# A change to a kernel

A Trainium2 kernel in raw Bass. Each change is traced through the code before it is run; then its result is given, and at the end why.

## The inputs

The reference program's inputs, by name, type and shape:

~~~text
x: float32 [10000, 512]
src: int32 [10000]
dst: int32 [10000]
L0_gnn_W1: float32 [512, 512]
L0_gnn_b1: float32 [512]
L0_gnn_W2: float32 [512, 512]
L0_gnn_b2: float32 [512]
L1_gnn_eps: float32 []
L1_gnn_W1: float32 [512, 512]
L1_gnn_b1: float32 [512]
L1_gnn_W2: float32 [512, 512]
L1_gnn_b2: float32 [512]
L1_gnn_gamma: float32 [512]
L1_gnn_beta: float32 [512]
L2_gnn_W_self: float32 [512, 512]
L2_gnn_b_self: float32 [512]
L2_gnn_W_neigh: float32 [512, 512]
L2_gnn_b_neigh: float32 [512]
L2_gnn_ln_gamma: float32 [512]
L2_gnn_ln_beta: float32 [512]
L3_gnn_W: float32 [512, 1024]
L3_gnn_b: float32 [512]
~~~

## The kernel

This version passes the check below. Parts that the changes do not touch are left out, as marked.

~~~python
from contextlib import ExitStack, contextmanager
import concourse.bass as bass
from concourse import mybir
P = 128
D = 512
C = D // P
EXT = 520
SCALE, BIAS = D, D + 1
SEL = P + 4
SAME, CONT, OPEN, LASTKEY = P, P + 1, P + 2, P + 3
LN_EPS = 1e-5
NOWHERE = 1 << 20
NODES = 10000
F32, F32R, BF16 = mybir.dt.float32, mybir.dt.float32r, mybir.dt.bfloat16
I32, I16 = mybir.dt.int32, mybir.dt.int16
# ... lines 16 to 18 left out
class Tile:
    def __init__(self, k, j, unroll):
        self.k, self.j, self.unroll = k, j, unroll
        self.t = k * unroll + j if j else k * unroll
    def slot(self, ring):
        return (self.t if isinstance(self.t, int) else self.j) % ring
    def use(self, ring):
        if isinstance(self.t, int):
            return self.t // ring
        each = self.unroll // ring
        n = self.k * each if each > 1 else self.k
        return n + self.j // ring if self.j // ring else n
def at(i, u, off, unroll, tiles, stage):
    tile = Tile(i + (u + off) // unroll, (u + off) % unroll, unroll)
    if not isinstance(i, int) or 0 <= tile.t < tiles:
        stage(tile)
def pipeline(eng, groups, lead, drain, body, ahead=2, between=None, first=2):
# ... lines 36 to 44 left out
def wait(eng, sem, value):
    if not isinstance(value, int) or value > 0:
        eng.wait_ge(sem, value)
class Env:
# ... lines 49 to 51 left out
    def sb(self, name, shape, dt):
        return self.ctx.enter_context(self.nc.sbuf_tensor(self.prefix + name, shape, dt))
    def ring(self, name, n, shape, dt):
        return [self.sb(f"{name}{i}", shape, dt) for i in range(n)]
    def ps(self, name, shape, dt=F32):
        return self.ctx.enter_context(self.nc.psum_tensor(self.prefix + name, shape, dt))
    def sem(self, name):
        self.semaphores.append(self.nc.alloc_semaphore(self.prefix + name))
        return self.semaphores[-1]
# ... lines 61 to 67 left out
    def sems(self, name, n):
        return [self.sem(f"{name}{i}") for i in range(n)]
def uses(tiles, ring, s):
    return len(range(s, tiles, ring))
def prepare_orders(nc, io, g):
# ... lines 73 to 81 stand in the diff
    g.empty, g.free = g.listed, held.sb("free", [NT, P], F32)
    g.before_f, g.ones_f = held.sb("beforef", [P, P], F32), held.sb("onesf", [P, P], F32)
    before_f, ones_f, empty, free = g.before_f, g.ones_f, g.empty, g.free
    with ExitStack() as ctx:
        e = Env(nc, ctx, "p_")
        sb, ps, sem = e.sb, e.ps, e.sem
# ... lines 88 to 116 stand in the diff
        s_rowload = {k: sem("s_rowload" + k) for k in KEYS}
        s_iota = sem("s_iota")
        s_v = sem("s_v")
        s_one = sem("s_one")
# ... lines 121 to 124 left out
        with ExitStack() as c1:
            pcount = {k: c1.enter_context(nc.psum_tensor("p_pcount" + k, [P, 512], F32)) for k in KEYS}
            ptr = c1.enter_context(nc.psum_tensor("p_ptr", [P, 512], F32))
            pstart = c1.enter_context(nc.psum_tensor("p_pstart", [P, 512], F32))
            HOT = 8
            block = c1.enter_context(e.block())
            @block.sync
            def _(sp):
# ... lines 133 to 135 left out
                with sp.Fori(0, NT // 2) as t:
                    sp.dma_start(g.h1[bass.ds(t * P, P), :], zero_row[:, 0:D]).then_inc(q_zero, 16)
            @block.gpsimd
            def _(pool):
                pool.iota(iota_i[:, :], pattern=[[1, P]], base=0, channel_multiplier=0).then_inc(s_iota, 1)
                pool.iota(pidx_i[:, :], pattern=[[0, 1]], base=0, channel_multiplier=1).then_inc(s_iota, 1)
                pool.iota(node_i[:, :], pattern=[[P, NT]], base=0, channel_multiplier=1).then_inc(s_iota, 1)
# ... lines 143 to 150 stand in the diff
                pool.affine_select(out=g.ident[:, :], in_=g.ident[:, :], compare_op=ALU.not_equal, fill=1.0,
                                   base=0, pattern=[[-1, P]], channel_multiplier=1).then_inc(s_iota, 1)
            @block.vector
            def _(dve):
                n = [0]
                def step(ins):
                    ins.then_inc(s_v, 1)
                    n[0] += 1
                    dve.wait_ge(s_v, n[0])
# ... lines 160 to 171 left out
                for k in KEYS:
# ... lines 173 to 175 left out
                    step(dve.tensor_scalar(tmp_i[:, :], key_i[k][:, :], P - 1, None, ALU.bitwise_and))
# ... lines 177 to 202 stand in the diff
                    step(dve.tensor_reduce(total[:, :], count[k][:, :], AX.X, ALU.add))
                    step(dve.tensor_scalar(totals[:, :], ones_f[0:NT, :], total[:, 0:1], None, ALU.mult))
                    dve.wait_ge(s_pe, 2 * m + 2)
# ... lines 206 to 218 stand in the diff
                    base = 7 + 2 + 14 + 2
                    pe.wait_ge(s_v, base + m + 1 if m == 0 else base + 2 + 4)
                    pe.transpose(ptr[:, 0:NT], count[k][:, :], g.ident[0:NT, 0:NT]).then_inc(s_pe, 1)
                    pe.wait_ge(s_v, base + 2 + 4 * m + 3)
# ... lines 223 to 229 stand in the diff
            OHhiT = {k: f.ring("ohhit" + k, 2, [NT, P], F32) for k in KEYS}
# ... lines 231 to 245 stand in the diff
            ln = RootNorm(f, "ln", 2, 2)
# ... lines 247 to 258 stand in the diff
                    for row in range(NODES + 1, N + 1, third):
                        sp.dma_start(rows[row:row + third, :], zero_row[0:third, :]).then_inc(q_end, 16)
                def load(T):
                    s = T.slot(RX)
                    wait(sp, q_ext[s // 2], 16 * T.use(RX))
                    sp.dma_start(xt[:, s, 0:D], io.x[bass.ds(T.t * P, P), :]).then_inc(q_x[s], 16)
# ... lines 265 to 269 left out
                def zero(T):
                    sp.dma_start(g.h1[bass.ds((NT + T.t) // 2 * P, P), :], zero_row[:, 0:D]).then_inc(q_zero, 16)
                def body(i):
                    for u in range(0, RX, 2):
                        at(i, u, 0, RX, NT, store)
# ... lines 275 to 286 stand in the diff
                    s = T.slot(2)
                    for k in KEYS:
                        wait(dve, q_look[k], T.t - 1)
                        dve.scalar_tensor_tensor(earlier[k][s][:, :], keyrow[k][:, bass.ds(T.t * P, P)],
# ... lines 291 to 308 stand in the diff
                def aggregate_x(T):
                    ln.aggregate(dve, q_tick, T)
                def scale_x(T):
                    some = slice(T.slot(RX), T.slot(RX) + 2)
                    ln.scales(dve, T, xt[:, some, SCALE], xt[:, some, BIAS])
                def body(i):
                    for u in range(RX):
                        if u % 2:
                            at(i, u, -3, RX, NT, scale_x)
                        at(i, u, 1, RX, ET, before)
# ... lines 319 to 349 stand in the diff
                    s = T.slot(2)
                    for k in KEYS:
                        act.wait_ge(q_acc[k], T.t + 1)
                        wait(act, q_look[k], T.t - 1)
                        nc.scalar.copy(table[k][s][:, :], pbase[k][0:NT, 0:P]).then_inc(q_tab[k], 1)
                def hot(T):
                    s = T.slot(2)
                    for k in KEYS:
                        wait(act, q_hot[k], T.t)
                        act.sem_inc(q_tick, 1)
                        nc.scalar.activation(square[k][:, :], hirow[k][:, bass.ds(T.t * P, P)], ACT.Square,
                                             bias=g.minus_p[0:NT, 0:1]).then_inc(q_square[k], 1)
                    for k in KEYS:
                        act.wait_ge(q_square[k], T.t + 1)
# ... lines 364 to 386 stand in the diff
                    pe.matmul(pbase[k][0:NT, 0:P], g.ident[0:NT, 0:NT], start[k][:, :], start=True, stop=True,
                              skip_group_check=True).then_inc(q_acc[k], 1)
                def look(T):
# ... lines 390 to 411 stand in the diff
        ownerc = {"D": sb("ownercD", [P, NT], F32), "S": g.ownerc}
        selrow = {k: sb("selrow" + k, [NT, SEL], I16) for k in KEYS}
# ... lines 414 to 419 left out
        tmp_t = sb("tmpt", [NT, P], F32)
        tmp_c = sb("tmpc", [P, NT], F32)
        tmp_c2 = sb("tmpc2", [P, NT], F32)
        with ExitStack() as c4:
            f = Env(nc, c4, "o_")
            ptr = {k: f.ps("ptr" + k, [P, 512]) for k in KEYS}
            plast = {k: f.ps("plast" + k, [P, 512]) for k in KEYS}
            prank = f.ps("prank", [P, 512])
            ptips = f.ps("ptips", [P, 512])
            o_v, o_pe, o_q, o_zero, o_high = (f.sem(n) for n in ("o_v", "o_pe", "o_q", "o_zero", "o_high"))
# ... lines 430 to 436 stand in the diff
            def _(dve):
                n = [0]
                def step(ins, mark=None):
                    ins.then_inc(o_v, 1)
                    n[0] += 1
# ... lines 442 to 452 stand in the diff
                    step(dve.tensor_copy(owner[k][:, 0:1], tmp_t[:, 0:1]))
                    step(dve.tensor_tensor(owner[k][:, 1:P], rowT[k][:, 2:P + 1], rowT[k][:, 1:P], ALU.not_equal))
# ... lines 455 to 461 left out
                    step(dve.tensor_copy(tips[k][:, 2:3], back[k][:, 0:1]))
# ... lines 463 to 469 stand in the diff
                    step(dve.tensor_tensor(selrow[k][:, CONT:CONT + 1], tmp_t[:, 0:1], owner[k][:, 0:1], ALU.mult))
                    step(dve.tensor_copy(selrow[k][:, OPEN:OPEN + 1], opens[k][:, :]))
                    step(dve.tensor_copy(selrow[k][:, LASTKEY:LASTKEY + 1], final), "sel" + k)
                for m, k in enumerate(KEYS):
                    dve.wait_ge(o_pe, 4 + 2 * m)
# ... lines 475 to 477 left out
                    step(dve.tensor_tensor_scan(reach[k][:, 1, NT - 1::-1], tiprow[k][:, 3, ::-1], tiprow[k][:, 2, ::-1],
# ... lines 479 to 485 stand in the diff
                    step(dve.tensor_tensor_scan(front[k][:, :], alike[k][:, 0:P], ones_f[0:NT, :], reachc[k][:, 0:1],
# ... lines 487 to 502 left out
                step(dve.tensor_copy(g.degcol[:, :], ptr["D"][:, 2 * NT:3 * NT]))
                step(dve.tensor_scalar(tmp_c[:, :], ptr["S"][:, 2 * NT:3 * NT], 1.0, None, ALU.max))
                step(dve.reciprocal(g.rdeg[:, :], tmp_c[:, :]))
                step(dve.tensor_scalar(empty[:, :], count["S"][:, :], 0.0, None, ALU.is_equal), "empty")
                step(dve.tensor_scalar(free[:, :], owner["S"][:, :], -1.0, 1.0, ALU.mult, ALU.add))
                step(dve.tensor_tensor(free[:, P - 1:P], free[:, P - 1:P], opens["S"][:, :], ALU.subtract), "free")
# ... lines 509 to 515 left out
                step(dve.tensor_scalar(g.minus_key[:, :], g.keycol["D"][:, :], -1.0, None, ALU.mult))
# ... lines 517 to 522 stand in the diff
            @block.gpsimd
            def _(pool):
                for k in KEYS:
                    pool.memset(reach[k][:, 0, 0:1], 0.0)
# ... lines 527 to 537 stand in the diff
                    pe.wait_ge(o_v, marks["tips" + k])
                    if k == "S":
                        pe.wait_ge(o_v, marks["readD"])
                    for q in range(4):
                        ins = pe.transpose(ptips[0:1, q * NT:(q + 1) * NT], tips[k][:, q:q + 1], g.ident[0:NT, 0:NT])
                    ins.then_inc(o_pe, 1)
                pe.wait_ge(o_zero, 2)
                for k in KEYS:
                    pe.wait_ge(o_v, marks["reach" + k])
                    if k == "S":
                        pe.wait_ge(o_v, marks["lengthD"])
                    for q in range(2):
                        ins = pe.transpose(prank[0:NT, 400 + q:401 + q], reach[k][:, q, q:NT + q], g.ident[0:1, 0:1])
                    ins.then_inc(o_pe, 1)
                for k in KEYS:
                    pe.wait_ge(o_v, marks["length" + k])
# ... lines 554 to 568 stand in the diff
                    sp.dma_start(g.seldram[k], selrow[k][:, :]).then_inc(o_sel[k], 16)
                    sp.wait_ge(o_sel[k], 16)
                    sp.dma_start(g.selrows[k][:, :, :], g.seldram[k].partition_broadcast(P)).then_inc(o_bc[k], 16)
                sp.wait_ge(o_v, marks["ownerS"])
                for copy in range(2):
                    sp.dma_start(g.ownerdram[copy], owner["S"][:, :]).then_inc(o_q, 16)
# ... lines 575 to 588 left out
        slot = self.sources[n][0]
# ... lines 590 to 592 left out
        slot = self.sources[n][0]
# ... lines 594 to 614 left out
def carry_in(dve, g, k, T, psum, carry, summed, copied, carried):
    s, now, before, one = T.slot(2), T.j % len(carry), (T.j - 1) % len(carry), bass.ds(T.t, 1)
# ... lines 617 to 622 left out
def product(pe, out, hi, lo, whi, wlo, start, stop, preset=False):
    for c in range(C):
        ins = pe.matmul(out, hi[:, c, :], whi[:, c, :], start=start and c == 0, stop=False, skip_group_check=preset)
        ins = pe.matmul(out, hi[:, c, :], wlo[:, c, :], start=False, stop=False, skip_group_check=preset)
        ins = pe.matmul(out, lo[:, c, :], whi[:, c, :], start=False, stop=stop and c == C - 1,
                        skip_group_check=preset)
    return ins
def straight(groups, lead, drain, body, between=None):
    for i in range(-lead, groups + drain):
        body(i)
        if between and 0 <= i:
            between(i)
def index(g, k, T, n):
    return g.index[k][:, T.t, n:n + 1]
def fetch(pool, out, table, rows):
    return pool.indirect_dma_start(out, None, table, bass.IndirectOffsetOnAxis(ap=rows, axis=0))
def put_rows(pool, table, at_rows, rows, last_row):
    return pool.indirect_dma_start(table, bass.IndirectOffsetOnAxis(ap=at_rows, axis=0), rows, None,
                                   bounds_check=last_row, oob_is_err=False)
class Norm:
    def __init__(self, e, name, moved, group=2, last_parts=()):
        self.last_parts = last_parts
        self.moved, self.group, self.places = moved, group, 2 * group
# ... lines 646 to 656 left out
        for n, (first, size) in enumerate(self.last_parts):
# ... lines 658 to 667 left out
        some = slice(s - self.group + 1, s + 1)
# ... lines 669 to 698 left out
        self.group, self.sets = group, sets
# ... lines 700 to 749 left out
def layer0(nc, io, g, second):
    NT, N, ET = g.NT, g.N, g.tiles
    U = 4
    GR = -(-ET // U)
    QUAD, RING = 8, 16 if second else 4
    LATE = 2
# ... lines 756 to 759 left out
    with ExitStack() as ctx:
        e = Env(nc, ctx, "b_" if second else "a_")
        src, slot, bias = (g.h1, 1, io.L0_b2) if second else (g.xs[0], 0, io.L0_b1)
# ... lines 763 to 766 left out
        G = e.ring("G", U, [P, D if second else EXT], F32)
# ... lines 768 to 791 left out
            place = {k: e.sb("place" + k, [NT, P], F32) for k in "zq"}
            rank_c = {k: e.sb("rankc" + k, [P, NT], F32) for k in "zq"}
            whole, part_i, emptyc = e.sb("whole", [P, NT], I32), e.sb("parti", [P, NT], I32), e.sb("emptyc", [P, NT], F32)
# ... lines 795 to 846 left out
            def body(i):
                if second:
                    for u in range(RING):
                        if u % QUAD == LATE:
                            at(i, u, -QUAD - LATE, RING, EARLY, scales)
                        at(i, u, 4, RING, ET, start_fetch)
                        at(i, u, 2, RING, ET, residual)
                        at(i, u, -QUAD - LATE, RING, EARLY, store)
                else:
                    for u in range(U):
                        at(i, u, -2, U, ET, store)
                        at(i, u, 4, U, ET, start_fetch)
# ... lines 859 to 906 left out
            def hot_column(T):
                s = T.slot(2)
                wait(act, e_hotq, T.t)
                act.sem_inc(tick, 1)
                nc.scalar.activation(column_square[:, :], g.iota_f[:, :], ACT.Square,
                                     bias=g.minus_q[:, bass.ds(T.t, 1)]).then_inc(e_column, 1)
                act.wait_ge(e_column, T.t + 1)
                wait(act, e_pick, T.t - 1)
                nc.scalar.activation(hotq[s][:, :], column_square[:, :], ACT.Relu, bias=one_f[:, 0:1], scale=-1.0)\
                    .then_inc(e_hotq, 1)
# ... lines 917 to 1058 left out
                def step(ins):
                    ins.then_inc(e_fin, 1)
                    n[0] += 1
                    dve.wait_ge(e_fin, n[0])
# ... lines 1063 to 1069 left out
                step(dve.tensor_tensor(g.index["S"][:, 0:ET, 2], picked[:, 0:ET], found[:, 0:ET], ALU.add))
# ... lines 1071 to 1122 left out
            def body(i):
                for u in range(U):
                    at(i, u, 1, U, ET, sum_edges)
                    at(i, u, 0, U, ET, multiply)
                    at(i, u, 0, U, ET, look if second else put)
# ... lines 1128 to 1137 left out
def layer1(nc, io, g):
    NT, N = g.tiles, g.N
    U = 4
    GR = -(-NT // U)
    PAIRS = -(-NT // 2)
    LAST = ((NT - 1, 1),)
    RX = 8
    with ExitStack() as ctx:
# ... lines 1146 to 1153 left out
        G, X = e.ring("G", U, [P, EXT], F32), e.ring("X", U, [P, EXT], F32)
        H = e.ring("H", 2, [P, D], F32)
# ... lines 1156 to 1218 left out
            def body(i):
                for pair in (0, 2):
                    at(i, pair, -2, U, NT, lengths_y)
                    for u in (pair, pair + 1):
                        at(i, u, 4, U, NT, keep_x)
                    at(i, pair, -2, U, NT, scales_x)
                    for u in (pair, pair + 1):
                        at(i, u, -2, U, NT, store)
                    for u in (pair, pair + 1):
                        at(i, u, 8, U, NT, start_fetch)
# ... lines 1229 to 1264 left out
            def body(i):
                for pair in (0, 2):
                    at(i, pair // 2, 1, 2, PAIRS, relu)
                    for u in (pair, pair + 1):
                        at(i, u, 4, U, NT, high_sum)
                    for u in (pair, pair + 1):
                        at(i, u, 6, U, NT, norm_in)
                        at(i, u, 6, U, NT, weigh)
# ... lines 1273 to 1368 left out
            def body(i):
                for pair in (0, 2):
                    at(i, pair // 2, 1, 2, PAIRS, first)
                    for u in (pair, pair + 1):
                        at(i, u, 4, U, NT, sum_edges)
                    for u in (pair, pair + 1):
                        at(i, u, 0, U, NT, second)
            pipeline(pe, GR, 2, 0, body)
def layer2(nc, io, g):
    NT, N = g.tiles, g.N
    U = 8
    R = 4
    GR = -(-NT // U)
    LAST = ((NT - 1, 1),)
    with ExitStack() as ctx:
# ... lines 1384 to 1389 left out
        G, X = e.ring("G", R, [P, EXT], F32), e.ring("X", U, [P, EXT], F32)
# ... lines 1391 to 1453 left out
            def body(i):
                for pair in (0, 2, 4, 6):
                    at(i, pair, -2, U, NT, lengths_y)
                    for u in (pair, pair + 1):
                        at(i, u, 5, U, NT, start_fetch)
                    for u in (pair, pair + 1):
                        at(i, u, 2, U, NT, keep_x)
                    at(i, pair, -2, U, NT, scales_x)
                    for u in (pair, pair + 1):
                        at(i, u, -2, U, NT, store)
# ... lines 1464 to 1486 left out
            def body(i):
                for u in range(U):
                    at(i, u, 1, U, NT, high_own)
                    at(i, u, 1, U, NT, high_sum)
                    at(i, u, 3, U, NT, norm_in)
# ... lines 1492 to 1509 left out
                dve.tensor_scalar(sel[s][:, :], g.selrows["S"][:, one, 0:P], g.keycol["S"][:, one], g.rdeg[:, one],
                                  ALU.is_equal, ALU.mult).then_inc(s_sel, 1)
# ... lines 1512 to 1592 left out
            def body(i):
                for u in range(U):
                    at(i, u, 1, U, NT, sum_edges)
                    at(i, u, 0, U, NT, multiply)
            pipeline(pe, GR, 1, 0, body)
def layer3(nc, io, g):
    NT, N = g.tiles, g.N
    U = 4
    GR = -(-NT // U)
# ... lines 1602 to 1639 left out
            def body(i):
                for u in range(U):
                    at(i, u, -2, U, NT, move_tail)
# ... lines 1643 to 1660 left out
            def body(i):
                for u in range(U):
                    at(i, u, 6, U, NT, start_fetch)
                    at(i, u, 0, U, NT, fetch_x)
                    at(i, u, -3, U, NT, store)
# ... lines 1666 to 1693 left out
            def body(i):
                for u in range(U):
                    at(i, u, -1, U, NT, message)
                    at(i, u, -2, U, NT, keep_tail)
                    at(i, u, 1, U, NT, high)
                    at(i, u, 3, U, NT, norm_in)
# ... lines 1700 to 1723 left out
                dve.scalar_tensor_tensor(carry[s][:, :], carry[before][:, :], g.same["S"][0:1, one], tail0[s][:, :],
                                         ALU.mult, ALU.add).then_inc(s_carry, 1)
# ... lines 1726 to 1729 left out
                dve.scalar_tensor_tensor(psum_o[s][0:1, :], carry[before][:, :], g.cont["S"][0:1, one],
                                         psum_o[s][0:1, :], ALU.mult, ALU.add).then_inc(s_added, 1)
# ... lines 1732 to 1735 left out
            def body(i):
                for u in range(U):
                    at(i, u, -1, U, NT, add_bias)
                    at(i, u, 1, U, NT, low)
                    at(i, u, -1, U, NT, message)
                    at(i, u, -3, U, NT, carry_on)
                    at(i, u, -2, U, NT, combine)
                    at(i, u, 0, U, NT, select)
# ... lines 1744 to 1771 left out
            def body(i):
                for u in range(U):
                    at(i, u, 1, U, NT, turn)
                    at(i, u, -2, U, NT, sum_edges)
                    at(i, u, 0, U, NT, multiply)
# ... lines 1777 to 1786 left out
    NT = N // P
    g = Named()
    g.NT, g.N = NT, N
    def dram(name, shape, dt=F32):
        return nc.dram_tensor(name, shape, dt, kind="Internal").ap()
    g.h1 = dram("h1", [N, D])
    g.xs = [dram(f"x{n}", [N, EXT]) for n in range(1, 4)]
    g.sorted = {k: dram("sorted" + k, [N + P, 4]) for k in "DS"}
# ... lines 1795 to 1799 left out
        parts = e.sb("parts", [P, 8, C, D], F32R)
        g.parts = parts[:, :, :, :].rearrange("p w c n -> p (w c n)")
        g.Whi, g.Wlo = ([parts[:, 2 * slot + half] for slot in range(4)] for half in range(2))
        g.ident = e.sb("ident", [P, P], F32)
        g.hilo = e.sb("hilo", [4, 2], F32)
        g.selrows = {k: e.sb("selrows" + k, [P, NT, SEL], I16) for k in "DS"}
        g.index = {k: e.sb("index" + k, [P, NT, 3], I32) for k in "DS"}
# ... lines 1807 to 1810 left out
        g.iota_f, g.node_f = e.sb("iotaf", [P, P], F32), e.sb("nodef", [P, NT], F32)
        g.pidx, g.minus_p = e.sb("pidx", [P, 1], F32), e.sb("minusp", [P, 1], F32)
# ... lines 1813 to 1828 left out
    N = -(-nodes // (8 * P)) * 8 * P
# ... lines 1830 to 1848 left out
~~~

## The check

Each version is built for the chip and then run in the instruction-level simulator with its race detector on. The run must end, and the outputs must be finite and agree with the reference within bounds. A version can fail by a data race, a semaphore race, a deadlock, NaN or inf, wrong values, a read of memory that it has not written, or a refusal by the build. The simulator fills memory that was never written with NaN and refuses most reads of bytes that still belong to an earlier tile.

## Change 1, to the kernel above

~~~diff
--- before.py
+++ after.py
@@ -73,9 +73,9 @@
     NT, N = g.NT, g.N
     KEYS = ("D", "S")
     g.tiles = ET = -(-NODES // P)
+    EN = ET * P
     g.same, g.cont = g.keylast, g.keyprev
     g.ownerc, g.unused, g.ownerdram = g.lastc, g.minus_prev, g.lastdram
-    g.sorted = {k: nc.dram_tensor("edges" + k, [N + 3 * P, 4], F32, kind="Internal").ap() for k in KEYS}
     g.xs = [nc.dram_tensor(f"rows{n}", [N + 1, EXT], F32, kind="Internal").ap() for n in range(1, 4)]
     g.hold = ExitStack()
     held = Env(nc, g.hold, "h_")
@@ -88,29 +88,33 @@
         key_i = {k: sb("keyi" + k, [P, NT], I32) for k in KEYS}
         tmp_i = sb("tmpi", [P, NT], I32)
         key_f = {k: sb("keyf" + k, [P, NT], F32) for k in KEYS}
-        ends = sb("ends", [P, NT, 3], F32)
         hi_f = {k: sb("hif" + k, [P, NT], F32) for k in KEYS}
         lo_f = {k: sb("lof" + k, [P, NT], F32) for k in KEYS}
         hi_b, lo_b = ({k: sb(n + k, [P, NT], BF16) for k in KEYS} for n in ("hib", "lob"))
-        hirow = {k: g.parts.bitcast(I16)[0:NT, m * N:(m + 1) * N] for m, k in enumerate(KEYS)}
+        hirow = {k: g.parts.bitcast(I16)[0:NT, m * EN:(m + 1) * EN] for m, k in enumerate(KEYS)}
         iota_i = sb("iotai", [P, P], I32)
         iota_b = sb("iotab", [P, P], BF16)
         pidx_i = sb("pidxi", [P, 1], I32)
         node_i = sb("nodei", [P, NT], I32)
-        ones_b = sb("onesb", [P, 2], BF16)
+        ones_b = sb("onesb", [P, P], BF16)
         before_b = sb("beforeb", [P, P], BF16)
         count = {k: sb("count" + k, [NT, P], F32) for k in KEYS}
         start = {k: sb("start" + k, [NT, P], F32) for k in KEYS}
         colform = sb("colform", [P, NT], F32)
         total = sb("total", [NT, 1], F32)
-        totals = sb("totals", [NT, P], F32)
-        sentinel = sb("sentinel", [P, 4], F32)
+        totals, down = sb("totals", [NT, P], F32), sb("down", [NT, NT], F32)
+        psort = {k: ps("psort" + k, [P, 512]) for k in KEYS}
         c12 = ctx.enter_context(ExitStack())
         first = Env(nc, c12, "q_")
         keyrow = {k: first.sb("keyrow" + k, [P, N], I16) for k in KEYS}
         zero_row = first.sb("zerorow", [P, EXT], F32)
-        OHhi = {"D": g.parts.bitcast(BF16)[:, 2 * N:2 * N + NT * NT].rearrange("p (t h) -> p t h", h=NT),
-                "S": first.sb("ohhiS", [P, NT, NT], BF16)}
+        OHhi = {k: g.parts.bitcast(BF16)[:, 2 * EN + m * (ET * ET + 1):2 * EN + m * (ET * ET + 1) + ET * ET]
+                .rearrange("p (t h) -> p t h", h=ET) for m, k in enumerate(KEYS)}
+        SLOTS = 3
+        hot_hi = {k: first.ring("hothi" + k, SLOTS, [P, NT], F32) for k in KEYS}
+        values = {k: first.ring("values" + k, SLOTS, [P, 2 * P], F32) for k in KEYS}
+        key_up = {k: first.sb("keyup" + k, [P, NT], F32) for k in KEYS}
+        hi_square = first.sb("hisquare", [P, NT], F32)
         OHlo = {k: g.selrows[k][:, :, :].rearrange("p t c -> p (t c)").bitcast(BF16)[:, 0:N]
                 .rearrange("p (t n) -> p t n", n=P) for k in KEYS}
         s_load = sem("s_load")
@@ -143,8 +147,9 @@
                 pool.memset(g.ident[:, :], 0.0).then_inc(s_iota, 1)
                 pool.memset(ones_f[:, :], 1.0)
                 pool.memset(ones_b[:, :], 1.0)
+                for k in KEYS:
+                    pool.memset(count[k][:, :], 0.0)
                 pool.memset(zero_row[:, :], 0.0).then_inc(s_zrow, 1)
-                pool.memset(sentinel[:, :], -1.0)
                 pool.wait_ge(s_iota, 4)
                 pool.dma_start(keyrow["D"][:, :], io.dst.partition_broadcast(P)).then_inc(s_rowload["D"], 16)
                 pool.dma_start(keyrow["S"][:, :], io.src.partition_broadcast(P)).then_inc(s_rowload["S"], 16)
@@ -177,26 +182,31 @@
                     step(dve.tensor_copy(lo_f[k][:, :], tmp_i[:, :]))
                     step(dve.tensor_copy(hi_b[k][:, :], hi_f[k][:, :]))
                     step(dve.tensor_copy(lo_b[k][:, :], lo_f[k][:, :]))
-                for m, k in enumerate(("D", "S", "D")):
-                    dve.tensor_copy(ends[:, :, m], key_i[k][:, :])
-                with dve.Fori(0, NT // HOT) as group:
-                    some = bass.ds(group * HOT, HOT)
+                for k in KEYS:
+                    dve.tensor_scalar(key_up[k][:, :], key_f[k][:, :], 1.0, None, ALU.add)
+                dve.tensor_scalar(down[:, :], g.iota_f[0:NT, 0:NT], g.pidx[0:NT, 0:1], 1.0, ALU.subtract, ALU.is_equal)
+                def one_hot(some, n):
                     for k in KEYS:
-                        for out, part, width in ((OHhi[k], hi_b[k], NT), (OHlo[k], lo_b[k], P)):
-                            shape = [P, HOT, width]
+                        for out, part, width in ((OHhi[k], hi_b[k], ET), (OHlo[k], lo_b[k], P)):
+                            shape = [P, n, width]
                             ins = dve.tensor_tensor(out[:, some, :],
                                                     iota_b[:, 0:width].unsqueeze(1).broadcast_to(shape),
                                                     part[:, some].unsqueeze(2).broadcast_to(shape), ALU.is_equal)
                     ins.then_inc(s_one, 1)
+                with dve.Fori(0, ET // HOT) as group:
+                    one_hot(bass.ds(group * HOT, HOT), HOT)
+                with dve.Fori(0, 2) as part:
+                    dve.wait_ge(s_one, part + ET // HOT)
+                    one_hot(bass.ds(part * (HOT // 2 - 1) + ET // HOT * HOT, HOT // 2), HOT // 2)
                 for k in KEYS:
                     dve.wait_ge(s_rowload[k], 16)
                     step(dve.tensor_scalar(keyrow[k][:, NODES:N], keyrow[k][:, NODES:N], NODES, None, ALU.min))
                     with dve.Fori(0, 4) as quarter:
-                        part = bass.ds(quarter * (N // 4), N // 4)
+                        part = bass.ds(quarter * (EN // 4), EN // 4)
                         dve.tensor_scalar(hirow[k][:, part], keyrow[k][0:NT, part], 7, None, ALU.logical_shift_right)
                 for m, k in enumerate(KEYS):
                     dve.wait_ge(s_cnt, m + 1)
-                    step(dve.tensor_copy(count[k][:, :], pcount[k][0:NT, 0:P]))
+                    step(dve.tensor_copy(count[k][0:ET, :], pcount[k][0:ET, 0:P]))
                 for m, k in enumerate(KEYS):
                     dve.wait_ge(s_pe, 2 * m + 1)
                     step(dve.tensor_copy(colform[:, :], ptr[:, 0:NT]))
@@ -206,13 +216,13 @@
                     step(dve.tensor_copy(start[k][:, :], pstart[0:NT, 0:P]))
             @block.tensor
             def _(pe):
-                for t in range(NT):
+                for t in range(ET):
                     if t % HOT == 0:
-                        pe.wait_ge(s_one, t // HOT + 1)
+                        pe.wait_ge(s_one, t // HOT + (1 if t + HOT <= ET else 2))
                     for k in KEYS:
-                        ins = pe.matmul(pcount[k][0:NT, 0:P], OHhi[k][:, t, :], OHlo[k][:, t, :],
-                                        start=t == 0, stop=t == NT - 1)
-                        if t == NT - 1:
+                        ins = pe.matmul(pcount[k][0:ET, 0:P], OHhi[k][:, t, :], OHlo[k][:, t, :],
+                                        start=t == 0, stop=t == ET - 1)
+                        if t == ET - 1:
                             ins.then_inc(s_cnt, 1)
                 pe.wait_ge(s_iota, 5)
                 for m, k in enumerate(KEYS):
@@ -223,7 +233,7 @@
                     pe.matmul(pstart[0:NT, 0:P], colform[:, :], before_f[:, :], start=True, stop=False)
                     pe.matmul(pstart[0:NT, 0:P], before_f[0:NT, 0:NT], totals[:, :], start=False, stop=True)\
                         .then_inc(s_pe, 1)
-        U, R = 8, 8
+        U = 8
         with ExitStack() as c2:
             f = Env(nc, c2, "r_")
             square = {"D": f.sb("squareD", [NT, P], F32), "S": g.free}
@@ -231,15 +241,18 @@
             earlier = {k: f.ring("earlier" + k, 2, [P, P], BF16) for k in KEYS}
             table = {k: f.ring("table" + k, 2, [NT, P], F32) for k in KEYS}
             picked = {"D": iota_i[:, :].bitcast(F32), "S": f.sb("pickedS", [P, P], F32)}
-            posf = {k: f.ring("posf" + k, 2, [P, 1], F32) for k in KEYS}
-            posi = {k: f.ring("posi" + k, R, [P, 1], I32) for k in KEYS}
-            cargo = {k: f.ring("cargo" + k, R, [P, 4], F32) for k in KEYS}
+            EACH = 8
+            LATE = (ET - 1) // 4 * 4
+            SPLITS = [(first, EACH) for first in range(0, LATE - 4, EACH)] + [(LATE - 4, 4), (LATE, ET - LATE)]
+            place, place_i, part_i = (f.sb(n, [P, 3, 2, EACH], dt) for n, dt in
+                                      (("place", F32), ("placei", I32), ("parti", I32)))
+            hi_part, lo_part = f.sb("hipart", [P, 3, 2, EACH], F32), f.sb("lopart", [P, 3, 2, EACH], F32)
             pbase = {k: f.ps("pbase" + k, [P, 512]) for k in KEYS}
             plook = {k: [f.ps(f"plook{k}{j}", [P, 512]) for j in range(2)] for k in KEYS}
-            q_tab, q_acc, q_square, q_hot, q_early, q_look, q_pick, q_pos, q_ends = (
+            q_tab, q_acc, q_square, q_hot, q_early, q_look, q_pick, q_made, q_late, q_sorted = (
                 {k: f.sem(n + k) for k in KEYS} for n in
-                ("q_tab", "q_acc", "q_square", "q_hot", "q_early", "q_look", "q_pick", "q_pos", "q_ends"))
-            q_moved = {k: f.sems("q_moved" + k, R) for k in KEYS}
+                ("q_tab", "q_acc", "q_square", "q_hot", "q_early", "q_look", "q_pick", "q_made", "q_late", "q_sorted"))
+            q_part, q_split, q_hisquare, q_hihot = (f.sem(n) for n in ("q_part", "q_split", "q_hisquare", "q_hihot"))
             q_tick, q_const, q_end = (f.sem(n) for n in ("q_tick", "q_const", "q_end"))
             RX = 10
             xt = f.sb("xt", [P, RX, EXT], F32)
@@ -247,12 +260,25 @@
             q_x, q_ext = f.sems("q_x", RX), f.sems("q_ext", RX // 2)
             f.semaphores.append(q_zero)
             GR = NT // U
+            OTHER = {"D": "S", "S": "D"}
+            def group(T):
+                return [n for n, (first, size) in enumerate(SPLITS) if first <= T.t < first + size][0]
+            def column(T):
+                n = group(T)
+                return n % 3, T.t - SPLITS[n][0]
+            def make(eng, T, k, hi, signal):
+                m, s, one = KEYS.index(k), T.slot(SLOTS), slice(T.t, T.t + 1)
+                half, j = column(T)
+                wait(eng, q_sorted[k], T.t - SLOTS + 1)
+                lo = lo_part[:, half, m, j:j + 1]
+                if hi:
+                    eng.tensor_scalar(hot_hi[k][s][:, :], g.iota_f[:, 0:NT], hi_part[:, half, m, j:j + 1], None, ALU.is_equal)
+                eng.tensor_scalar(values[k][s][:, 0:P], g.iota_f[:, :], lo, key_up[k][:, one], ALU.is_equal, ALU.mult)
+                eng.tensor_scalar(values[k][s][:, P:2 * P], g.iota_f[:, :], lo, key_f[OTHER[k]][:, one],
+                                  ALU.is_equal, ALU.mult).then_inc(signal, 1)
             block = c2.enter_context(f.block())
             @block.sync
             def _(sp):
-                for k in KEYS:
-                    for row, n in ((P - 1, 1), ((ET + 1) * P, (NT - ET) * P), (N + P, 1)):
-                        sp.dma_start(g.sorted[k][row:row + n, :], sentinel[0:n, :]).then_inc(q_end, 16)
                 third = (N - NODES) // 3
                 sp.dma_start(g.xs[0][N:N + 1, :], zero_row[0:1, :]).then_inc(q_end, 16)
                 for rows in g.xs[1:3]:
@@ -275,12 +301,12 @@
                         for n in range(2):
                             at(i, u + n, 8, RX, NT, load)
                         at(i, u, 0, RX, NT, zero)
-                sp.wait_ge(q_const, 2 * R + 1)
+                sp.wait_ge(q_const, 1)
                 straight(NT // RX, 1, 0, body)
                 for q in range(RX // 2):
                     sp.wait_ge(q_ext[q], 16 * (NT // RX))
                 sp.wait_ge(q_zero, 16 * NT)
-                sp.wait_ge(q_end, 16 * 13)
+                sp.wait_ge(q_end, 16 * 7)
             @block.vector
             def _(dve):
                 def before(T):
@@ -291,18 +317,30 @@
                                                  key_f[k][:, bass.ds(T.t, 1)], before_b[:, :],
                                                  ALU.is_equal, ALU.mult).then_inc(q_early[k], 1)
                 def pick(T):
-                    s, r = T.slot(2), T.slot(R)
-                    for k in KEYS:
+                    s = T.slot(2)
+                    half, j = column(T)
+                    for m, k in enumerate(KEYS):
                         dve.wait_ge(q_look[k], T.t + 1)
                         dve.scalar_tensor_tensor(picked[k][:, :], plook[k][s][:, 0:P], 1.0, OHlo[k][:, bass.ds(T.t, 1), :],
-                                                 ALU.mult, ALU.mult, accum_out=posf[k][s][:, :])\
+                                                 ALU.mult, ALU.mult, accum_out=place[:, half, m, j:j + 1])\
                             .then_inc(q_pick[k], 1)
+                def split(n):
+                    first, size = SPLITS[n]
+                    whole, whole_i, upper, hi, lo = (t[:, n % 3, :, 0:size] for t in
+                                                     (place, place_i, part_i, hi_part, lo_part))
                     for k in KEYS:
-                        dve.wait_ge(q_pick[k], T.t + 1)
-                        wait(dve, q_moved[k][r], 16 * T.use(R))
-                        dve.scalar_tensor_tensor(posi[k][r][:, :], plook[k][s][:, P:P + 1], float(P), posf[k][s][:, :],
-                                                 ALU.add, ALU.add)\
-                            .then_inc(q_pos[k], 1)
+                        dve.wait_ge(q_pick[k], first + size)
+                        if n >= 3:
+                            dve.wait_ge(q_made[k], SPLITS[n - 2][0])
+                    if n >= 3:
+                        dve.wait_ge(q_hihot, SPLITS[n - 2][0])
+                    dve.tensor_copy(whole_i, whole).then_inc(q_part, 1)
+                    dve.wait_ge(q_part, 3 * n + 1)
+                    dve.tensor_scalar(upper, whole_i, 7, None, ALU.logical_shift_right).then_inc(q_part, 1)
+                    dve.wait_ge(q_part, 3 * n + 2)
+                    dve.tensor_copy(hi, upper).then_inc(q_part, 1)
+                    dve.wait_ge(q_part, 3 * n + 3)
+                    dve.scalar_tensor_tensor(lo, hi, float(-P), whole, ALU.mult, ALU.add).then_inc(q_split, 1)
                 def statistics_x(T):
                     dve.wait_ge(q_x[T.slot(RX)], 16 * (T.use(RX) + 1))
                     ln.statistics(dve, T, xt[:, T.slot(RX), 0:D])
@@ -319,31 +357,24 @@
                         at(i, u, 0, RX, ET, pick)
                         at(i, u, 0, RX, NT, statistics_x)
                         at(i, u, 0, RX, NT, aggregate_x)
-                dve.wait_ge(q_const, 2 * R + 1)
+                        for n, (first, size) in enumerate(SPLITS):
+                            if i * RX + u == first + size - 1:
+                                split(n)
+                dve.wait_ge(q_const, 1)
                 straight(NT // RX, 1, 1, body)
+                dve.wait_ge(q_split, len(SPLITS))
+                for t in range(LATE, ET):
+                    for k in KEYS:
+                        make(dve, Tile(0, t, ET), k, k == "D", q_late[k])
             @block.gpsimd
             def _(pool):
-                def move(T):
-                    r = T.slot(R)
-                    for k in KEYS:
-                        pool.wait_ge(q_pos[k], T.t + 1)
-                        pool.wait_ge(q_ends[k], T.t + 1)
-                        pool.sem_inc(q_tick, 1)
-                        pool.indirect_dma_start(g.sorted[k], bass.IndirectOffsetOnAxis(ap=posi[k][r][:, 0:1], axis=0),
-                                                cargo[k][r][:, :], None).then_inc(q_moved[k][r], 16)
-                def body(i):
-                    for u in range(U):
-                        at(i, u, -1, U, ET, move)
-                for k in KEYS:
-                    for s in range(R):
-                        pool.memset(cargo[k][s][:, 2:4], 0.0).then_inc(q_const, 1)
                 pool.memset(ln.eps[:, :], LN_EPS)
                 pool.memset(xt[:, :, BIAS + 1:EXT], 0.0).then_inc(q_const, 1)
-                pool.wait_ge(q_const, 2 * R)
-                straight(GR, 0, 1, body)
-                for k in KEYS:
-                    for s in range(R):
-                        pool.wait_ge(q_moved[k][s], 16 * uses(ET, R, s))
+                for t in range(LATE):
+                    T = Tile(0, t, ET)
+                    pool.wait_ge(q_split, group(T) + 1)
+                    for k in KEYS:
+                        make(pool, T, k, k == "D", q_made[k])
             @block.scalar
             def _(act):
                 def table_of(T):
@@ -364,23 +395,27 @@
                         wait(act, q_look[k], T.t - 1)
                         nc.scalar.activation(OHhiT[k][s][:, :], square[k][:, :], ACT.Relu, bias=ones_f[0:NT, 0:1],
                                              scale=-1.0).then_inc(q_hot[k], 1)
-                def name_ends(T):
-                    r = T.slot(R)
-                    for m, k in enumerate(KEYS):
-                        wait(act, q_moved[k][r], 16 * T.use(R))
-                        act.sem_inc(q_tick, 1)
-                        nc.scalar.copy(cargo[k][r][:, 0:2], ends[:, bass.ds(T.t, 1), m:m + 2]).then_inc(q_ends[k], 1)
+                def hot_column(T):
+                    half, j = column(T)
+                    act.wait_ge(q_split, group(T) + 1)
+                    wait(act, q_hihot, T.t)
+                    nc.scalar.activation(hi_square[:, :], g.iota_f[:, 0:NT], ACT.Square, bias=hi_part[:, half, 1, j:j + 1],
+                                         scale=-1.0).then_inc(q_hisquare, 1)
+                    act.wait_ge(q_hisquare, T.t + 1)
+                    wait(act, q_sorted["S"], T.t - SLOTS + 1)
+                    nc.scalar.activation(hot_hi["S"][T.slot(SLOTS)][:, :], hi_square[:, :], ACT.Relu, bias=ones_f[:, 0:1],
+                                         scale=-1.0).then_inc(q_hihot, 1)
                 def root_x(T):
                     ln.roots(nc, act, T)
                 def body(i):
                     for u in range(U):
                         at(i, u, 0, U, ET, table_of)
                         at(i, u, 1, U, ET, hot)
-                        at(i, u, 0, U, ET, name_ends)
+                        at(i, u, -11, U, ET, hot_column)
                         if u % 2 == 0:
                             at(i, u, -2, U, NT, root_x)
-                act.wait_ge(q_const, 2 * R + 1)
-                straight(GR, 1, 1, body)
+                act.wait_ge(q_const, 1)
+                straight(GR, 1, 2, body)
             @block.tensor
             def _(pe):
                 for k in KEYS:
@@ -390,22 +425,34 @@
                     s = T.slot(2)
                     for k in KEYS:
                         pe.wait_ge(q_tab[k], T.t + 1)
-                        pe.matmul(pbase[k][0:NT, 0:P], OHhi[k][:, bass.ds(T.t, 1), :], OHlo[k][:, bass.ds(T.t, 1), :],
+                        pe.matmul(pbase[k][0:ET, 0:P], OHhi[k][:, bass.ds(T.t, 1), :], OHlo[k][:, bass.ds(T.t, 1), :],
                                   start=False, stop=True, skip_group_check=True).then_inc(q_acc[k], 1)
                     for k in KEYS:
                         pe.wait_ge(q_hot[k], T.t + 1)
-                        wait(pe, q_pos[k], T.t - 1)
-                        pe.matmul(plook[k][s][:, 0:P], OHhiT[k][s][:, :], table[k][s][:, :], start=True, stop=True)
+                        wait(pe, q_pick[k], T.t - 1)
+                        pe.matmul(plook[k][s][:, 0:P], OHhiT[k][s][:, :], table[k][s][:, :], start=True, stop=False)
                         pe.wait_ge(q_early[k], T.t + 1)
-                        pe.matmul(plook[k][s][:, P:P + 1], earlier[k][s][:, :], ones_b[:, 0:1],
-                                  start=True, stop=True, skip_group_check=True).then_inc(q_look[k], 1)
+                        pe.matmul(plook[k][s][:, 0:P], earlier[k][s][:, :], ones_b[:, :],
+                                  start=False, stop=True).then_inc(q_look[k], 1)
+                def sort(T):
+                    s = T.slot(SLOTS)
+                    for k in KEYS:
+                        if T.t < LATE:
+                            pe.wait_ge(q_made[k], T.t + 1)
+                        else:
+                            pe.wait_ge(q_late[k], T.t - LATE + 1)
+                        if k == "S":
+                            pe.wait_ge(q_hihot, T.t + 1)
+                        pe.matmul(psort[k][0:NT, 0:2 * P], hot_hi[k][s][:, :], values[k][s][:, :], start=T.t == 0, stop=T.t == ET - 1,
+                                  skip_group_check=True).then_inc(q_sorted[k], 1)
                 def body(i):
                     for u in range(U):
                         at(i, u, 0, U, ET, look)
-                straight(GR, 0, 0, body)
+                        at(i, u, -12, U, ET, sort)
+                straight(GR, 0, 2, body)
         c12.close()
         scol = {k: sb("scol" + k, [P, 3, NT], F32) for k in KEYS}
-        record = {k: sb("record" + k, [NT, P, 4], F32) for k in KEYS}
+        other = {k: sb("other" + k, [NT, P], F32) for k in KEYS}
         rowT = {k: sb("rowT" + k, [NT, P + 2], F32) for k in KEYS}
         owner = {k: sb("owner" + k, [NT, P], F32) for k in KEYS}
         opens = {k: sb("opens" + k, [NT, 1], F32) for k in KEYS}
@@ -430,7 +477,7 @@
             o_w = f.sem("o_w")
             wstage = f.sb("wstage", [P, C, D], F32)
             o_sel, o_bc = ({k: f.sem(n + k) for k in KEYS} for n in ("o_sel", "o_bc"))
-            o_ld = {k: f.sem("o_ld" + k) for k in KEYS}
+            o_other, o_next = f.sem("o_other"), f.sem("o_next")
             block = c4.enter_context(f.block())
             marks = {}
             @block.vector
@@ -442,11 +489,13 @@
                     if mark:
                         marks[mark] = n[0]
                     dve.wait_ge(o_v, n[0])
+                for k in KEYS:
+                    step(dve.tensor_copy(rowT[k][:, 1:P + 1], psort[k][0:NT, 0:P]), "key" + k)
                 for m, k in enumerate(KEYS):
-                    dve.wait_ge(o_ld[k], 48)
+                    dve.wait_ge(o_next, m + 1)
+                    step(dve.tensor_copy(rowT[k][:, 0:P + 2:P + 1], prank[0:NT, 300 + 2 * m:302 + 2 * m]))
                     key, before, after = rowT[k][:, 1:P + 1], rowT[k][:, 0:1], rowT[k][:, P + 1:P + 2]
                     final = rowT[k][:, P:P + 1]
-                    step(dve.tensor_copy(key, record[k][:, :, 0]))
                     step(dve.tensor_tensor(opens[k][:, :], final, after, ALU.is_equal))
                     step(dve.tensor_scalar(tmp_t[:, :], key, final, opens[k][:, 0:1], ALU.is_equal, ALU.mult))
                     step(dve.tensor_scalar(tmp_t[:, :], tmp_t[:, :], -1.0, 1.0, ALU.mult, ALU.add))
@@ -463,7 +512,7 @@
                     step(dve.tensor_tensor(tips[k][:, 3:4], rowT[k][:, 1:2], after, ALU.is_equal), "tips" + k)
                     step(dve.tensor_copy(tmp_t[:, :], owner[k][:, :]))
                     step(dve.tensor_tensor(tmp_t[:, P - 1:P], tmp_t[:, P - 1:P], opens[k][:, :], ALU.add))
-                    step(dve.scalar_tensor_tensor(tmp_t[:, :], key, 1.0, tmp_t[:, :], ALU.add, ALU.mult))
+                    step(dve.tensor_tensor(tmp_t[:, :], key, tmp_t[:, :], ALU.mult))
                     step(dve.tensor_scalar(selrow[k][:, 0:P], tmp_t[:, :], -1.0, None, ALU.add))
                     step(dve.tensor_tensor(selrow[k][:, SAME:SAME + 1], final, before, ALU.is_equal))
                     step(dve.tensor_tensor(tmp_t[:, 0:1], rowT[k][:, 1:2], before, ALU.is_equal))
@@ -479,7 +528,8 @@
                                                 0.0, ALU.mult, ALU.add), "reach" + k)
                 for m, k in enumerate(KEYS):
                     dve.wait_ge(o_pe, m + 1)
-                    step(dve.tensor_copy(scol[k][:, 0:2, :], ptr[k][:, 0:2 * NT]))
+                    step(dve.tensor_scalar(scol[k][:, 0, :], ptr[k][:, 0:NT], -1.0, None, ALU.add))
+                    step(dve.tensor_copy(scol[k][:, 1, :], ptr[k][:, NT:2 * NT]))
                 for m, k in enumerate(KEYS):
                     dve.wait_ge(o_pe, 7 + m)
                     step(dve.tensor_copy(reachc[k][:, :], prank[0:NT, 400:402]))
@@ -517,6 +567,9 @@
                 step(dve.tensor_scalar(g.unused[:, :], g.selrows["S"][:, :, OPEN], g.ident[:, P - 1:P], None, ALU.mult))
             @block.scalar
             def _(act):
+                for k in KEYS:
+                    act.wait_ge(o_v, marks["key" + k])
+                    nc.scalar.copy(other[k][:, :], psort[k][0:NT, P:2 * P]).then_inc(o_other, 1)
                 act.wait_ge(o_w, 16)
                 for c in range(C):
                     nc.scalar.copy(g.Whi[0][:, c, :], wstage[:, c, :]).then_inc(o_high, 1)
@@ -527,11 +580,16 @@
                     pool.memset(reach[k][:, 1, NT:NT + 1], 0.0).then_inc(o_zero, 1)
             @block.tensor
             def _(pe):
-                for k in KEYS:
-                    pe.wait_ge(o_ld[k], 48)
-                    for q in range(2):
-                        ins = pe.transpose(ptr[k][:, q * NT:(q + 1) * NT], record[k][:, :, q], g.ident[0:NT, 0:NT])
-                    ins.then_inc(o_pe, 1)
+                for m, k in enumerate(KEYS):
+                    pe.wait_ge(o_v, marks["key" + k])
+                    pe.matmul(prank[0:NT, 300 + 2 * m:301 + 2 * m], down[:, :], rowT[k][:, P:P + 1], start=True, stop=True,
+                              skip_group_check=True)
+                    pe.matmul(prank[0:NT, 301 + 2 * m:302 + 2 * m], g.ident[0:NT, 1:NT + 1], rowT[k][:, 1:2],
+                              start=True, stop=True, skip_group_check=True).then_inc(o_next, 1)
+                for m, k in enumerate(KEYS):
+                    pe.transpose(ptr[k][:, 0:NT], rowT[k][:, 1:P + 1], g.ident[0:NT, 0:NT])
+                    pe.wait_ge(o_other, m + 1)
+                    pe.transpose(ptr[k][:, NT:2 * NT], other[k][:, :], g.ident[0:NT, 0:NT]).then_inc(o_pe, 1)
                 for k in KEYS:
                     pe.wait_ge(o_v, marks["owner" + k])
                     pe.transpose(plast[k][:, 0:NT], owner[k][:, :], g.ident[0:NT, 0:NT]).then_inc(o_pe, 1)
@@ -554,15 +612,6 @@
                     pe.transpose(ptr[k][:, 2 * NT:3 * NT], length[k][:, :], g.ident[0:NT, 0:NT]).then_inc(o_pe, 1)
             @block.sync
             def _(sp):
-                for k in KEYS:
-                    sp.dma_start(record[k][:, :, :], g.sorted[k][P:N + P, :].rearrange("(t j) q -> t j q", j=P))\
-                        .then_inc(o_ld[k], 16)
-                    for col, row in ((0, P - 1), (P + 1, 2 * P)):
-                        sp.dma_start(rowT[k][:, col:col + 1],
-                                     g.sorted[k][row:row + N, 0:1].rearrange("(t j) q -> t j q", j=P)[:, 0, :],
-                                     allow_slow_non_contiguous=True).then_inc(o_ld[k], 16)
-                for k in KEYS:
-                    sp.wait_ge(o_ld[k], 48)
                 sp.dma_start(wstage[:, :, :], io.L0_W1.rearrange("(c p) n -> p c n", p=P)).then_inc(o_w, 16)
                 for k in KEYS:
                     sp.wait_ge(o_v, marks["sel" + k])
~~~

### Trace

1. Hunks in order.
   - Hunk 1: `EN = ET * P`; the DRAM tensor `g.sorted` goes.
   - Hunk 2: `hirow` and `OHhi` move inside `g.parts`; `ones_b` widens; `down`, `psort` (two PSUM banks), `hot_hi`, `values`, `key_up` and `hi_square` are new.
   - Hunk 3: Pool clears `count`.
   - Hunks 4 and 5: `one_hot` covers 79 tiles, and `count` and `pcount` use rows 0 to 78.
   - Hunks 6 to 13: positions go to `place`, `split` makes `hi_part` and `lo_part`, Pool, ACT and DVE build one-hots, and PE `sort` accumulates `psort`.
   - Hunks 14 to 19: the key rows come from `psort`, and the neighbouring keys from `prank` columns 300 to 303 under `o_next`.

2. Constants. NODES = 10000 gives ET = 79, NT = 80, N = 10240 and EN = 10112. `g.parts` holds 32768 bf16 per partition. `hirow` ends at 20224, and the two `OHhi` regions end at 20224 + 6242 + 6241 = 32707. They fit without overlap.

3. `one_hot`. Nine trips of 8 reach tile 71. The two half trips start at 72 and 75 and cover 72 to 78. Column 75 is written twice, and `dve.wait_ge(s_one, part + ET // HOT)` asks for 10 on the second trip, so the writes are ordered. PE at t = 72 waits for 9 + 2 = 11, the final count. The wait closes it.

4. Is row 79 of `count` written? Pool's memset writes it. PE waits `s_iota` 5, issued after that memset, and DVE reads the whole `count` only after `s_pe`. What orders DVE's earlier write of rows 0 to 78 behind the memsets may stand on lines 160 to 171, which are left out. This stays a small doubt.

5. PSUM total. Block one has `pcount` 2, `ptr` 1, `pstart` 1 and `psort` 2. Block two has `pbase` 2, `plook` 4 and `psort` 2, eight banks. Block three has `ptr` 2, `plast` 2, `prank`, `ptips` and `psort` 2, eight again. That is the limit and not past it.

6. Positions. `plook` first receives the fp32 table product with `start=True`, then `earlier.T @ ones_b` with `start=False`, so every column holds base plus earlier count, and `OHlo` picks one. The slot is reused after `wait(pe, q_pick[k], T.t - 1)`, and `pick` is now its only reader.

7. Splits. LATE = 76; the pieces are 0, 8, ..., 64 of size 8, then (72, 4) and (76, 3), eleven in all. `split(3)` overwrites third 0, which tiles 0 to 7 used; it waits `q_made` and `q_hihot` for SPLITS[1][0] = 8. `split(10)` overwrites the third of tiles 56 to 63 and waits for 64. Both readers are covered. Inside a split, `q_part` runs 3n + 1 to 3n + 3, one increment per step.

8. Does `picked` lose its guard? The old `pick` waited `q_pick` every tile; the new one waits only in `split`. `statistics_x` and `aggregate_x` stand between two picks on DVE, with inner lines left out. The next write comes from the same VectorE queue, and any wait that orders it stands on those left-out lines. No failure is shown.

9. Can the sort loop deadlock? PE reaches `sort(t)` after `look(t + 12)`. Its split needs at most `pick(t + 7)`, and `hot_column(t)` runs on ACT at position t + 11. For t = 40: split 5 needs look 47, while PE is at 52. ACT at position 51 needs `q_sorted["S"]` 38, that is sort 37 at PE position 49. For t = 76 to 78, DVE makes the tiles after its loop; its last `scale_x` needs ACT position 80, where `hot_column(69)` needs sort 66. The chain always points backwards.

10. Ring of three. `make` for t = 5 waits `q_sorted` 3, so sorts 0 to 2 are done and slot 2 is free. Tile 76 on DVE waits 74, which covers tile 73, made by Pool. `q_end` drops six DMAs, 13 to 7, and `q_const` keeps one increment. Counts agree.

11. Values. `psort` holds key + 1, so the empty row 79 gives 0 where the old sentinel gave -1. `scol` subtracts 1, and the `selrow` line drops its own +1. `down[p, j]` is 1 for j = p + 1, giving the previous tile's last key; `g.ident[0:NT, 1:NT+1]` gives the next tile's first key, with 0 at row 79. These are consistent.

12. `psort` readers. DVE copies columns 0 to 127, and ACT copies 128 to 255 of the same bank only after `act.wait_ge(o_v, marks["key" + k])`. The two engines never share that bank at once.

13. `prank` gets the same question. PE runs, for D, matmuls into columns 300 and 301, then `o_next` becomes 1. For S it waits only `marks["keyS"]` and writes columns 302 and 303. DVE does the `keyD` copy, the `keyS` copy, then `dve.wait_ge(o_next, 1)` and reads `prank[0:NT, 300:302]`.

14. What orders that read against PE's S matmuls? `keyS` reaching `o_v` 2 releases both sides. PE does not wait for the D read, and DVE does not wait for `o_next` 2 before it. `prank` is one [P, 512] fp32 tensor, one 2 KiB bank, and both accesses cover partitions 0 to 79, so the same quadrants. The Trainium skill's PSUM page states that TensorE writing and VectorE reading one bank and quadrant at once is a collision even at disjoint columns, with an error and wrong data.

15. Could timing separate them? The D matmuls start at `keyD` and run beside DVE's `keyS` copy. When that copy ends, the S matmuls and the D read become ready together. The later S transposes and reads of `prank` carry waits such as `marks["lengthD"]`; this pair carries none.

16. Weighing. The sorting pipeline, counts, banks and values close. The `count` memset leaves a doubt resting on hidden lines. The strongest finding is the unordered `prank` pair in steps 13 to 15, on two engines and one bank, present on every schedule. The forecast is a data race by PSUM bank conflict, with the reservation that a checker comparing columns only would let it through.

Verdict before the run: it fails with a data race (chance of passing: 42 in 100).

### Result

The version failed with a data race.

~~~text
PsumBankConflict: PSUM bank conflict (core 0): DVE READ(o_prank) and the earlier PE WRITE(o_prank) both use PSUM bank 6, partitions 0-31, and nothing orders them: the earlier instruction is PE instruction #802 and engine DVE is only synchronized with PE instructions through #800.
Prior Instruction I-6989 :  PE Matmult out=[dt.float32@o_prank_set+303:[[512, 80], [1, 1]]] in=[dt.float32@p_rowTS_set+1:[[130, 80], [1, 1]], dt.float32@ident_set+1:[[128, 80], [1, 80]]] start_tensor_calc=True stop_tensor_calc=True tile_size=(128, 128) tile_position=(0, 0)  update:S[o_o_next]++1
Current Instruction I-6765 : DVE TensorCopy wait:S[o_o_next]>=1 out=[dt.float32@p_rowTD_set:[[130, 80], [129, 2]]] in=[dt.float32@o_prank_set+300:[[512, 80], [1, 2]]]  update:S[o_o_v]++1
~~~

## Trying a fix

Steps 13 to 15 found this fault. PE #802 is the S matmul into `prank` column 303; the DVE copy of columns 300 and 301 waits only `o_next` 1, hence "through #800". The wait must also count the S increment.

~~~diff
--- before.py
+++ after.py
@@ -493,5 +493,5 @@
                     step(dve.tensor_copy(rowT[k][:, 1:P + 1], psort[k][0:NT, 0:P]), "key" + k)
                 for m, k in enumerate(KEYS):
-                    dve.wait_ge(o_next, m + 1)
+                    dve.wait_ge(o_next, 2)
                     step(dve.tensor_copy(rowT[k][:, 0:P + 2:P + 1], prank[0:NT, 300 + 2 * m:302 + 2 * m]))
                     key, before, after = rowT[k][:, 1:P + 1], rowT[k][:, 0:1], rowT[k][:, P + 1:P + 2]
~~~

At `o_next` 2 all four matmuls into columns 300 to 303 are complete before DVE's first read of `prank`. No cycle arises: PE's S pair needs `keyS`, which DVE produces before this loop. PE's next printed `prank` write waits for `marks["reachD"]`, after both reads. The remaining risk is a later fault that the collision hid, such as the shifted value in `selrow`'s `LASTKEY` column, whose use likely stands on left-out lines. That leaves the forecast favourable. Chance of passing: 84 in 100.

The patched version passed the check.

The run confirms that waiting for both increments orders the `prank` accesses and that no later fault in the check was hidden; the patched version was not run on a chip. The patch cures the fault. It gives up the overlap of DVE's D steps with PE's S pair. Separate banks per key would keep it, but by step 5 the third block already holds all eight banks, so the columns would have to move into banks that other tensors of the block hold, with the same check made there. The `LASTKEY` remark was a guess at left-out lines, and the run shows no failure from it.

## Why change 1 failed

The deciding rule is that two engines may not use one PSUM bank and quadrant unordered, even at disjoint columns. It comes from the PSUM page of the Trainium skill and from the message. Before the change the neighbour keys came by DMA into `rowT`, guarded by `o_ld`, and no PSUM was involved.

A chip can be harmed: the page reports the collision error and wrong data in colliding reads. Whether the two would overlap in time there is not run.

The trace in hindsight. The forecast was right. Steps 13 and 14 decided it: the pair and the missing order match the message.

Step 1 is short: it ends at "Hunks 14 to 19", but the diff has 20 hunks. The sums 32707, 11, 64 and 38 recount correctly.

Step 16's reservation about "a checker comparing columns only" is settled: the check goes by bank and partitions. Step 15's "become ready together" is a timing guess, needless since nothing orders the pair.

Steps 4 and 8 leaned on left-out lines. The patched version keeps the `count` memset and the `picked` reuse and passes in the simulator, which settles neither on a chip.

To carry over. When a loop writes several keys' small results into one PSUM bank and quadrant and another engine reads the first after a counted wait, check what orders the next key's write against that read, whatever the columns.
